# A change to a kernel

A Trainium2 kernel in Tile. Each change is traced through the code before it is run; then its result is given, and at the end why.

## The inputs

From the reference program:

~~~python
kernel_name = 'mk_adj_preln_d2_adj_256_8f8e17'
def setup_inputs(seed: int = 0):
    np.random.seed(seed)
    _w = jnp.asarray
    def _rec_inputs():
        import jax
        import jax.numpy as jnp
        _gk = jax.random.key(seed)
        x = -0.0005207 + 1.001 * jax.random.normal(jax.random.fold_in(_gk, 1), (8, 2048, 256), jnp.float32)
        _w = (1.0 + jnp.arange(2048, dtype=jnp.float32)) ** -0.5
        _w = _w / _w.mean()
        _pij = jnp.clip(0.0078125 * _w[:, None] * _w[None, :], 0.0, 1.0)
        _a = jax.random.uniform(jax.random.fold_in(_gk, 2), (2048, 2048)) < _pij
        adj = _a.astype(jnp.int32)
        return x, adj
    x, adj = _rec_inputs()
    def _L0_gnn_setup():
        import jax, jax.numpy as jnp
        import numpy as np
        import math
        CHUNK = 256
        NUM_HEADS = 4
        EPS = 1e-05
        key = jax.random.key(seed)
        ks = jax.random.split(key, 12)
        B, N, F = (4, 2048, 256)
        x = jax.random.normal(ks[0], (B, N, F), dtype=jnp.float32)
        adj_matrix = jax.random.randint(ks[1], (N, N), 0, 2, dtype=jnp.int32)
        s = 1.0 / math.sqrt(F)
        Wq = jax.random.normal(ks[2], (F, F), dtype=jnp.float32) * s
        bq = jnp.zeros((F,), dtype=jnp.float32)
        Wk = jax.random.normal(ks[3], (F, F), dtype=jnp.float32) * s
        bk = jnp.zeros((F,), dtype=jnp.float32)
        Wv = jax.random.normal(ks[4], (F, F), dtype=jnp.float32) * s
        bv = jnp.zeros((F,), dtype=jnp.float32)
        Wo = jax.random.normal(ks[5], (F, F), dtype=jnp.float32) * s
        bo = jnp.zeros((F,), dtype=jnp.float32)
        gamma = jnp.ones((F,), dtype=jnp.float32)
        beta = jnp.zeros((F,), dtype=jnp.float32)
        return {'x': x, 'adj_matrix': adj_matrix, 'Wq': Wq, 'bq': bq, 'Wk': Wk, 'bk': bk, 'Wv': Wv, 'bv': bv, 'Wo': Wo, 'bo': bo, 'gamma': gamma, 'beta': beta}
    _L0_gnn_all = _L0_gnn_setup()
    _L0_gnn_in = {k: v for k, v in _L0_gnn_all.items() if k in ('Wq', 'bq', 'Wk', 'bk', 'Wv', 'bv', 'Wo', 'bo', 'gamma', 'beta', )}
    del _L0_gnn_all
    def _L1_gnn_setup():
        import jax, jax.numpy as jnp
        import numpy as np
        IN_F = 256
        OUT_F = 256
        ALPHA = 0.01
        NEG_INF = -1000000000.0
        key = jax.random.key(seed)
        k_inp, k_adj, k_W, k_a = jax.random.split(key, 4)
        inp = jax.random.normal(k_inp, (8, 2048, IN_F), dtype=jnp.float32)
        adj = jax.random.randint(k_adj, (2048, 2048), 0, 2, dtype=jnp.int32)
        gain = 1.414
        lim_W = gain * np.sqrt(6.0 / (IN_F + OUT_F))
        W = jax.random.uniform(k_W, (IN_F, OUT_F), minval=-lim_W, maxval=lim_W, dtype=jnp.float32)
        lim_a = gain * np.sqrt(6.0 / (2 * OUT_F + 1))
        a = jax.random.uniform(k_a, (2 * OUT_F, 1), minval=-lim_a, maxval=lim_a, dtype=jnp.float32)
        return {'inp': inp, 'adj': adj, 'W': W, 'a': a}
    _L1_gnn_all = _L1_gnn_setup()
    _L1_gnn_in = {k: v for k, v in _L1_gnn_all.items() if k in ('W', 'a', )}
    del _L1_gnn_all
    return {
        "x": x,
        "adj": adj,
        "L0_gnn_Wq": _L0_gnn_in["Wq"],
        "L0_gnn_bq": _L0_gnn_in["bq"],
        "L0_gnn_Wk": _L0_gnn_in["Wk"],
        "L0_gnn_bk": _L0_gnn_in["bk"],
        "L0_gnn_Wv": _L0_gnn_in["Wv"],
        "L0_gnn_bv": _L0_gnn_in["bv"],
        "L0_gnn_Wo": _L0_gnn_in["Wo"],
        "L0_gnn_bo": _L0_gnn_in["bo"],
        "L0_gnn_gamma": _L0_gnn_in["gamma"],
        "L0_gnn_beta": _L0_gnn_in["beta"],
        "L1_gnn_W": _L1_gnn_in["W"],
        "L1_gnn_a": _L1_gnn_in["a"],
    }
~~~

## The kernel

This version passes the check below. Parts that the changes do not touch are left out, as marked.

~~~python
from contextlib import ExitStack
import concourse.bass as bass
import concourse.tile as tile
from concourse import mybir
from concourse.masks import make_identity
from concourse._compat import with_exitstack
F32 = mybir.dt.float32
BF16 = mybir.dt.bfloat16
I32 = mybir.dt.int32
I8 = mybir.dt.int8
AF = mybir.ActivationFunctionType
ALU = mybir.AluOpType
AX = mybir.AxisListType
PSUM = bass.MemoryType.PSUM
P = 128
# ... lines 16 to 22 left out
def gnn_two_layers(
# ... lines 24 to 35 left out
    gamma: bass.AP,
    beta: bass.AP,
# ... lines 38 to 40 left out
):
    nc = tc.nc
    B, N, F = x.shape
    FC = F // P
    DH = F // HEADS
    Q = P // 4
    NP = HEADS // 2
    NT = N // P
    NB = 512
    TB = NB // P
    NNB = N // NB
# ... lines 52 to 54 left out
    assert F == 256 and DH == 64 and N % NB == 0 and KT == 2
    const = ctx.enter_context(tc.tile_pool(name="const", bufs=1))
    xpool = ctx.enter_context(tc.tile_pool(name="xpool", bufs=2))
    small = ctx.enter_context(tc.tile_pool(name="small", bufs=4))
    ps = ctx.enter_context(tc.tile_pool(name="ps", bufs=2, space=PSUM))
    def ps_s():
        return ps.tile([P, 2, 512], F32, tag="s", name="ps_s")
    def ps_n():
        return ps.tile([P, 512], F32, tag="n", name="ps_n")
    def ps_t():
        return ps.tile([P, 512], F32, tag="t", name="ps_t")
    turn_about = [False, 0]
    def ps_m():
        if turn_about[0]:
            turn_about[1] += 1
# ... lines 70 to 81 stand in the diff
    make_identity(nc, ident)
    ident_b = const.tile([P, P], BF16, name="ident_b")
    nc.vector.tensor_copy(ident_b, ident)
    eps = const.tile([P, 1], F32, name="eps")
    nc.gpsimd.memset(eps, EPS)
    negshift = const.tile([P, 1], F32, name="negshift")
    nc.gpsimd.memset(negshift, -SHIFT)
    ones = const.tile([P, Q], F32, name="ones")
    nc.gpsimd.memset(ones, 1.0)
    wqT = const.tile([P, FC, F], F32, name="wqT")
    wkT = const.tile([P, FC, F], F32, name="wkT")
    wvT = const.tile([P, FC, F], F32, name="wvT")
    woT = const.tile([P, FC, F], F32, name="woT")
    w1s = const.tile([P, FC, F + 2], F32, name="w1s")
    kept = ctx.enter_context(tc.tile_pool(name="kept", bufs=1, space=bass.MemoryType.DRAM))
    bound_d = [kept.tile([P, NT, NB], I8, name=f"bound_d{nb}") for nb in range(NNB)]
    bounds, bounds1 = {}, {}
    def bound_tile():
        return xpool.tile([P, NT, NB], I8, tag="bound", name="bound", bufs=2)
# ... lines 101 to 104 left out
    def store_bounds(nb):
        nc.sync.dma_start(bound_d[nb], bounds[nb])
    lone = const.tile([P, NT], F32, name="lone")
    missing = const.tile([P, NT, 2], F32, name="missing")
    g = const.tile([P, NT, F + 1], F32, name="g")
    nc.gpsimd.memset(g[:, :, F:F + 1], 1.0)
    def row(src):
        return bass.AP(tensor=src.tensor, offset=src.offset, ap=[[0, P], [1, F]])
    def row_bcast(src, name):
        t = const.tile([P, F], F32, name=name)
        nc.sync.dma_start(t, row(src))
        return t
    def column(src, name):
        t = const.tile([P, FC], F32, name=name)
        nc.sync.dma_start(t, src.rearrange("(c p) -> p c", p=P))
        return t
    def load_x(b, nb, tag, bufs):
        t = xpool.tile([P, TB, F], F32, tag=tag, name=tag, bufs=bufs)
        nc.sync.dma_start(t, x[b, nb * NB:(nb + 1) * NB, :].rearrange("(t p) f -> p t f", p=P))
        return t
    def hn_tile(name="hn"):
        return work.tile([P, 2, F], F32, tag="hn", name=name, bufs=5)
    def first(piece):
        piece.kind = "first"
        return piece
    def pe(piece):
        piece.kind = "pe"
        return piece
# ... lines 133 to 136 left out
    def load_output_weight(w):
        raw = hn_tile("raw")
        for c in range(FC):
# ... lines 140 to 145 left out
    def turn_weight(raw, wT):
        pt = ps_m()
        for di in range(FC):
            for do in range(FC):
                k = di * FC + do
                nc.tensor.transpose(pt[:, k * P:(k + 1) * P], raw[:, do, di * P:(di + 1) * P], ident)
        nc.vector.tensor_copy(wT.rearrange("p c f -> p (c f)"), pt)
    HALF = N // 2
    def load_rows(t, half):
        rows = xpool.tile([P, HALF], I32, tag="x", name="rows", bufs=NNB)
        nc.sync.dma_start(rows, adj[t * P:(t + 1) * P, half * HALF:(half + 1) * HALF])
        return rows
    def missing_of(rows, t, half):
        z = work.tile([P, HALF], BF16, tag="hn", name="z", bufs=5)
        nc.vector.tensor_scalar(
            z, rows, 0.0, 0.0, op0=ALU.is_equal, op1=ALU.add, accum_out=missing[:, t, half:half + 1]
        )
        return z
    def turn_missing(z):
        pt = ps.tile([P, 8, P], BF16, tag="t", name="ps_z")
        for k in range(8):
            nc.tensor.transpose(pt[:, k, :], z[:, k * P:(k + 1) * P], ident_b)
        return pt
    def keep_bounds(pt, t, half):
        nc.scalar.activation(
            bounds[t // TB][:, half * 8:(half + 1) * 8, (t % TB) * P:(t % TB + 1) * P], pt, AF.Copy,
            scale=-2.0 * CLIP * SC, bias=CLIP * SC,
        )
    def find_lone():
        nc.vector.tensor_reduce(lone, missing, AX.X, ALU.add)
        nc.vector.tensor_scalar(lone, lone, float(N), None, op0=ALU.is_equal)
    def adjacency(nb):
        got = {}
        parts = [(nb * TB + i, half) for i in range(TB) for half in range(2)]
        def load(i):
            got[i] = load_rows(*parts[i])
        def find(i):
            got[i] = missing_of(got[i], *parts[i])
        def turn(i):
            got[i] = turn_missing(got[i])
        def keep(i):
# ... lines 187 to 198 stand in the diff
        return todo
    def norm_stats(t4, mv, tiles):
        for t in tiles:
            stats = small.tile([P, 6], F32, tag="stats", name="stats")
            nc.vector.bn_stats(stats, t4[:, t, :])
            nc.vector.bn_aggr(mv[:, t, :], stats)
    def norm_power(mv, rn):
        nc.scalar.activation(rn[:, 0, :], mv[:, :, 1], AF.Ln, bias=eps)
        nc.scalar.activation(rn[:, 0, :], rn[:, 0, :], AF.Exp, scale=-0.5)
    def norm_shift(mv, rn):
        nc.vector.scalar_tensor_tensor(
            rn[:, 1, :], mv[:, :, 0], -1.0, rn[:, 0, :], op0=ALU.mult, op1=ALU.mult
        )
    def norm_tiles(tag, bufs):
        mv = small.tile([P, TB, 2], F32, tag="mv", name="mv")
        rn = small.tile([P, 2, TB], F32, tag=tag, name=tag, bufs=bufs)
        return mv, rn
    def normed(t4, rn, t2):
        hn = hn_tile()
        for i in range(2):
            t = 2 * t2 + i
            nc.scalar.activation(
                hn[:, i, :], t4[:, t, :], AF.Relu, bias=rn[:, 1, t:t + 1], scale=rn[:, 0, t:t + 1]
            )
        return hn
    def transposed(hns, c):
        pt = ps_m()
        for t in range(TB):
            nc.tensor.transpose(pt[:, t * P:(t + 1) * P], hns[t // 2][:, t % 2, c * P:(c + 1) * P], ident)
        return pt
    class Projection:
# ... lines 230 to 236 stand in the diff
            if tiles[0] == 0:
                self.mv[nb], self.rn[nb] = norm_tiles("krn", 2 * NNB)
            norm_stats(self.x[nb], self.mv[nb], tiles)
        def power(self, nb):
            norm_power(self.mv[nb], self.rn[nb])
        def shift(self, nb):
            norm_shift(self.mv[nb], self.rn[nb])
        def norm(self, nb, t2):
            self.hns.setdefault(nb, []).append(normed(self.x[nb], self.rn[nb], t2))
        def turn(self, nb, c):
            self.put(nb, c)
            self.take(nb, c)
# ... lines 249 to 260 stand in the diff
        def qk(self, nb, part=None, bank=ps_m):
            cols = slice(nb * NB, (nb + 1) * NB)
            for i, (w, b_c, dst) in enumerate(((wqT, bq_c, self.q), (wkT, bk_c, self.k))):
                for do in range(FC) if part in (None, i) else ():
                    pp = bank()
                    for di in range(FC):
                        nc.tensor.matmul(
                            pp, w[:, di, do * P:(do + 1) * P], self.hT[nb][:, di, :],
                            start=di == 0, stop=di == FC - 1,
                        )
                    nc.scalar.activation(dst[do][:, cols], pp, AF.Identity, bias=b_c[:, do:do + 1])
        def values(self, nb):
            if self.v is None:
                self.v = work.tile([P, NT, F], F32, tag="v", name="v", bufs=1)
            for t2 in range(TB // 2):
                pp = ps_m()
                for i in range(2):
                    t = 2 * t2 + i
                    for di in range(FC):
                        nc.tensor.matmul(
                            pp[:, i * F:(i + 1) * F], self.hT[nb][:, di, t * P:(t + 1) * P], wvT[:, di, :],
                            start=di == 0, stop=di == FC - 1,
                        )
                t0 = nb * TB + 2 * t2
                nc.vector.tensor_tensor(
                    self.v[:, t0:t0 + 2, :], pp.rearrange("p (i f) -> p i f", i=2),
                    bv_r[:, None, :].to_broadcast([P, 2, F]), op=ALU.add,
                )
    SYNC = mybir.DependencyInfo(mybir.DependencyClass.Sync, mybir.DependencyReason.DATA)
    def fence(before, after):
        nop = nc.sync.nop()
        for x in before:
            tc.add_manual_dep(nop.ins, x.ins.name, SYNC, reason="both write one bank of PSUM")
        for x in after:
            tc.add_manual_dep(x.ins, nop.ins.name, SYNC, reason="both write one bank of PSUM")
    class Attention:
        STEPS = [(nb, j) for nb in range(NNB) for j in range(NCH)]
        ORDER = [(0, 1), (0, 0), (1, 1), (1, 0)]
        def __init__(self, proj):
            self.q, self.k, self.v = proj.q, proj.k, proj.v
            self.before, self.rest = {}, ()
            self.s, self.e, self.both, self.num, self.total, self.rz, self.prod, self.ctxT = ({} for _ in range(8))
        def logits(self, n, o, kt):
            nb, j = self.STEPS[n]
            p, i = self.ORDER[o]
            rows = slice(i * DH, (i + 1) * DH)
            if kt == 0:
                self.s[n, o] = ps_s()
# ... lines 309 to 314 left out
        def values(self, n, half, c, kt):
            nb, j = self.STEPS[n]
            rows = slice(half * DH, (half + 1) * DH)
            started = (n, c) in self.num
            if not started:
                self.num[n, c] = ps_n()
            made = []
            for h in range(HEADS):
                p, i = divmod(h, 2)
                at = h * DH + c * Q
                made.append(nc.tensor.matmul(
                    self.num[n, c][h * Q:(h + 1) * Q, :], self.v[rows, j * KT + kt, at:at + Q],
                    self.e[n, p][rows, i * KT + kt, :],
                    start=not started, stop=half == (1 if c else 0) and kt == KT - 1,
                ))
            return made
        def sums(self, n, half):
# ... lines 332 to 354 left out
        def add(self, n, p):
            self.both[n, p] = work.tile([P, 2, NB], F32, tag="both", name="both")
            e = self.e[n, p].rearrange("p (i k) q -> p k i q", k=KT)
            nc.gpsimd.tensor_tensor(self.both[n, p], e[:, 0], e[:, 1], op=ALU.add)
# ... lines 359 to 377 left out
        def begin(self, f, pieces=()):
            self.run(pieces, "first")
            if self.has(f - 3):
                made = {}
                for kt in range(KT):
                    for half, c in ((0, 0), (1, 1)):
                        made.setdefault(c, []).extend(self.values(f - 3, half, c, kt))
                for c in range(2):
                    fence(self.before.pop((f - 3, c)), made[c])
            if self.has(f - 1):
                self.clip(f - 1, 0)
            if self.has(f - 3):
                self.invert(f - 3)
            if self.has(f - 2):
                self.exponentials(f - 2, 3)
            if self.has(f - 1):
                self.exponentials(f - 1, 0)
            self.run(pieces, "pe")
            if self.has(f - 1):
                for kt in range(KT):
                    self.logits(f - 1, 1, kt)
                    self.logits(f - 1, 2, kt)
            if self.has(f - 3):
                self.scale(f - 3, 0)
                self.scale(f - 3, 1)
            if self.has(f - 2):
                self.add(f - 2, 1)
            if self.has(f - 3):
                self.gather(f - 3)
            self.rest = pieces
        def end(self, f, pieces=()):
# ... lines 409 to 416 left out
            if self.has(f - 2):
                made = {}
                for kt in range(KT):
                    for half, c in ((0, 1), (1, 0)):
                        made.setdefault(c, []).extend(self.values(f - 2, half, c, kt))
# ... lines 422 to 425 left out
            if self.has(f - 2):
                sums = self.sums(f - 2, 1)
# ... lines 428 to 431 left out
            self.run(pieces, None)
            self.run(pieces, "pe")
            if self.has(f - 2):
                fence(sums, self.sums(f - 2, 0))
            if self.has(f):
                self.logits(f, 0, 1)
            if self.has(f - 1):
                self.clip(f - 1, 3)
                self.add(f - 1, 0)
        @staticmethod
        def run(pieces, kind):
            for piece in pieces:
                if getattr(piece, "kind", None) == kind:
                    piece()
    class Between:
        def __init__(self, nb, proj, attention, sd, sums):
            self.nb, self.proj, self.attention, self.sd, self.sums = nb, proj, attention, sd, sums
            self.hn0, self.pp, self.hns = {}, {}, []
        def load(self):
            self.x4 = load_x(self.proj.b, self.nb, "x", NNB)
        def residual(self, t2):
            self.hn0[t2] = normed(self.x4, self.proj.rn[self.nb], t2)
        def output(self, t2):
            ctxT = self.attention.ctxT[self.nb]
            pp = self.pp[t2] = ps_m()
            for i in range(2):
                t = 2 * t2 + i
                for c in range(FC):
                    nc.tensor.matmul(
                        pp[:, i * F:(i + 1) * F], ctxT[:, c, t * P:(t + 1) * P], woT[:, c, :],
                        start=c == 0, stop=c == FC - 1,
                    )
        def take(self, t2):
            if t2 == 0:
                self.o4 = work.tile([P, TB, F], F32, tag="o4", name="o4", bufs=1)
                self.mv, self.rn = norm_tiles("rn", 4)
            nc.vector.tensor_tensor(
                self.o4[:, 2 * t2:2 * t2 + 2, :], self.pp[t2].rearrange("p (i f) -> p i f", i=2),
                self.hn0[t2], op=ALU.add,
            )
        def bias(self, t2):
            hn = self.hn0[t2]
            nc.vector.tensor_tensor(hn, hn, bo_r[:, None, :].to_broadcast([P, 2, F]), op=ALU.add)
        def stats(self, tiles):
            norm_stats(self.o4, self.mv, tiles)
        def power(self):
            norm_power(self.mv, self.rn)
        def shift(self):
            norm_shift(self.mv, self.rn)
        def scaled(self, tiles):
            for t in tiles:
                o = self.o4[:, t, :]
# ... lines 484 to 499 stand in the diff
            norm_stats(self.x4, self.mv1, tiles)
        def power1(self):
            norm_power(self.mv1, self.rn1)
        def shift1(self):
            norm_shift(self.mv1, self.rn1)
# ... lines 505 to 516 stand in the diff
            for di in range(FC):
                nc.tensor.matmul(
                    pp[:, 0:F + 2], self.hT[:, di, t * P:(t + 1) * P], w1s[:, di, :],
                    start=di == 0, stop=di == FC - 1,
                )
        def keep(self, t):
            pp = self.pp[t]
# ... lines 524 to 564 stand in the diff
            self.b, self.blocks, self.sd, self.sums = b, blocks, sd, sums
            self.src = {}
            self.cd = small.tile([P, 2, NT], F32, tag="cd", name="cd", bufs=2)
        def mean(self):
            hsum = self.hsum
            pm = ps_m()[:, 0:F]
            for c in range(FC):
                nc.tensor.matmul(
                    pm, hsum[:, c:c + 1].to_broadcast([P, P]), w1s[:, c, 0:F], start=c == 0, stop=c == FC - 1
                )
            self.average = work.tile([P, F], F32, tag="mean", name="mean", bufs=1)
            nc.scalar.activation(self.average, pm, AF.Relu, scale=1.0 / N)
        def total(self):
            hsum = self.hsum = small.tile([P, FC], F32, tag="hsum", name="hsum", bufs=1)
            nc.vector.tensor_reduce(hsum, self.sums.rearrange("p n c -> p c n"), AX.X, ALU.add)
        def targets(self, t0=0, t1=NT):
            d = self.sd[:, 1, t0:t1]
            nc.scalar.activation(self.cd[:, 0, t0:t1], d, AF.Exp)
            nc.scalar.activation(self.cd[:, 1, t0:t1], d, AF.Exp, scale=SLOPE, bias=negshift)
        def sources(self, nb):
            pt = ps_m() if nb < 2 or nb % 2 else ps_s()[:, 0, :]
            for i in range(TB):
                t = TB * nb + i
                nc.tensor.transpose(
                    pt[:, i * P:(i + 1) * P], self.sd[:, 0, t:t + 1].to_broadcast([P, P]), ident
                )
            self.src[nb] = work.tile([P, NB], F32, tag="hn", name="src", bufs=5)
            nc.scalar.activation(self.src[nb], pt, AF.Exp, scale=1.0 - SLOPE, bias=negshift)
        def weights(self, nb, j4):
            w = work.tile([P, 4, NB], F32, tag="e", name="w", bufs=5)
            for i in range(4):
                j = 4 * j4 + i
                nc.vector.tensor_scalar(
                    w[:, i, :], self.src[nb], self.cd[:, 0, j:j + 1], self.cd[:, 1, j:j + 1],
                    op0=ALU.mult, op1=ALU.max,
                )
                if i % 2:
                    two = w[:, i - 1:i + 1, :]
                    nc.vector.scalar_tensor_tensor(
                        two, bounds1[nb][:, j - 1:j + 1, :], 0.0, two, op0=ALU.is_gt, op1=ALU.mult
                    )
            return w
        def accumulators(self, nb):
            if nb % 2 == 0:
                return [a[:, i, :] for a in (ps_s(), ps_s()) for i in range(2)]
            return [ps_n(), ps_t(), ps_n(), ps_t()]
        def products(self, accs, w, j4):
            pairs = [(i, t) for i in range(4) for t in range(TB)]
            if 4 * j4 + 4 == NT:
                pairs = [(i, t) for t in range(TB) for i in range(4)]
            for i, t in pairs:
                j = 4 * j4 + i
                nc.tensor.matmul(
                    accs[t][:, 0:F + 1], w[:, i, t * P:(t + 1) * P], g[:, j, :],
                    start=j == 0, stop=j == NT - 1,
                )
        def finish(self, nb, accs, store=False):
            x4 = self.blocks[nb].x4
            for t in range(TB):
                acc = accs[t]
                rz = small.tile([P, 1], F32, tag="rz1", name="rz1")
                nc.vector.tensor_scalar(rz, acc[:, F:F + 1], 1e-37, None, op0=ALU.max)
                nc.vector.reciprocal(rz, rz)
                r = work.tile([P, F], F32, tag="r", name="r")
                nc.scalar.activation(r, acc[:, 0:F], AF.Relu, scale=rz)
                nc.vector.scalar_tensor_tensor(
                    r, self.average, lone[:, nb * TB + t:nb * TB + t + 1], r, op0=ALU.mult, op1=ALU.add
                )
                nc.gpsimd.tensor_tensor(x4[:, t, :], x4[:, t, :], r, op=ALU.add)
                if store:
                    at = (nb * TB + t) * P
                    nc.sync.dma_start(out[self.b, at:at + P, :], x4[:, t, :])
        def store(self, nb):
            nc.sync.dma_start(
                out[self.b, nb * NB:(nb + 1) * NB, :].rearrange("(t p) f -> p t f", p=P), self.blocks[nb].x4
            )
    E = mybir.EngineType
    ctx.enter_context(tc.manual_schedule(engines={E.PE, E.DVE, E.Activation, E.Pool, E.SP}))
    STEPS = len(Attention.STEPS)
    STEPS2 = 2 * STEPS
    HALVES = STEPS2 + 6
    PER = STEPS2 // NNB
# ... lines 647 to 655 left out
    proj.load(1)
    nearest = [(t, half) for t in range(TB) for half in range(2)]
    rows = {i: load_rows(*nearest[i]) for i in range(4)}
    proj.stats(0, range(TB))
    proj.power(0)
    for name, wT in (("q", wqT), ("k", wkT), ("v", wvT)):
        turn_weight(raws[name], wT)
    proj.shift(0)
# ... lines 664 to 669 left out
    gamma_r = row_bcast(gamma, "gamma_r")
    beta_r = row_bcast(beta, "beta_r")
    found = {i: missing_of(rows.pop(i), *nearest[i]) for i in range(2)}
    bounds[0] = bound_tile()
    proj.stats(1, range(TB))
    proj.power(1)
    proj.shift(1)
    for nb in range(NNB):
        for i in (2 * nb, 2 * nb + 1):
            keep_bounds(turn_missing(found.pop(i)), *nearest[i])
            if i + 4 < len(nearest):
                rows[i + 4] = load_rows(*nearest[i + 4])
        if nb + 1 < NNB:
            proj.norm(nb + 1, 0)
        proj.qk(nb, bank=ps_h)
        if nb + 1 < NNB:
            proj.norm(nb + 1, 1)
            for i in (2 * nb + 2, 2 * nb + 3):
                found[i] = missing_of(rows.pop(i), *nearest[i])
            if nb + 2 < NNB:
                proj.load(nb + 2)
            proj.turn(nb + 1, 0)
            proj.turn(nb + 1, 1)
            if nb + 2 < NNB:
                proj.stats(nb + 2, range(TB))
                proj.power(nb + 2)
                proj.shift(nb + 2)
        proj.values(nb)
    def layer1_weight():
        nc.sync.dma_start(w1s[:, :, 0:F], w1.rearrange("(c p) f -> p c f", p=P))
    def layer1_vector(i):
        a_r = work.tile([P, F], F32, tag="r", name="a_r")
        nc.sync.dma_start(a_r, row(a1[i * F:(i + 1) * F, 0]))
        prod = hn_tile("prod")
        for c in range(FC):
            nc.vector.scalar_tensor_tensor(
                prod[:, c, :], w1s[:, c, 0:F], 1.0, a_r, op0=ALU.mult, op1=ALU.mult,
                accum_out=w1s[:, c, F + i:F + i + 1],
            )
    once = {
        1: [lambda: raws.update(o=load_output_weight(wo)), layer1_weight],
        2: [lambda: store_bounds(0)],
        5: [pe(lambda: turn_weight(raws["o"], woT))],
        6: [lambda: layer1_vector(0)],
        7: [lambda: layer1_vector(1)],
        HALVES - PER: [find_lone],
    }
    for nb in range(1, NNB):
        for n, pieces in sorted(adjacency(nb).items()):
# ... lines 719 to 736 stand in the diff
        ws, accs = {}, {}
# ... lines 738 to 748 stand in the diff
        if b == 0:
# ... lines 750 to 791 stand in the diff
                for piece in todo.pop(n):
                    piece()
        for f in range(2, STEPS + 3):
# ... lines 795 to 817 stand in the diff
        last.take(1)
# ... lines 819 to 843 stand in the diff
        if ahead:
            ahead.norm(3, 0)
            ahead.norm(3, 1)
            ahead.qk(2)
        last.norm1(0)
# ... lines 849 to 866 stand in the diff
            one.targets()
# ... lines 868 to 887 stand in the diff
                one.sources(nb + 1)
            one.products(accs[nb], ws.pop(i), j4)
            if j4 == 0 and nb > 0:
                one.finish(nb - 1, accs[nb - 1])
            if j4 == 0 and nb > 0 and nb + 1 < NNB:
                fetch(bounds1, nb + 1)
            if ahead and (nb, j4) == (NNB - 1, 0):
# ... lines 895 to 917 stand in the diff
]
def kernel(**inputs):
    import numpy as _np
    import concourse.bacc as _bacc
    import concourse.tile as _tile
    from concourse import mybir as _mybir
    from concourse.bass_utils import run_bass_kernel_spmd as _run
    nc = _bacc.Bacc("TRN2", target_bir_lowering=False, num_devices=1)
    arrays, args = {}, []
    for name in _INS:
        a = _np.ascontiguousarray(inputs[name])
        arrays[f"in_{name}_dram"] = a
        args.append(nc.dram_tensor(f"in_{name}_dram", a.shape, _mybir.dt.from_np(a.dtype), kind="ExternalInput").ap())
    shape = tuple(arrays["in_x_dram"].shape)
    args.append(nc.dram_tensor("out_0_dram", shape, F32, kind="ExternalOutput").ap())
# ... lines 933 to 936 left out
~~~

## The check

Each version is built for the chip and then run in the instruction-level simulator with its race detector on. The run must end, and the outputs must be finite and agree with the reference within bounds. A version can fail by a data race, a semaphore race, a deadlock, NaN or inf, wrong values, a read of memory that it has not written, or a refusal by the build. The simulator fills memory that was never written with NaN and refuses most reads of bytes that still belong to an earlier tile. Tile gives a tile its slot at its first write; tiles of one tag take their slots in the order in which the code first writes them, while other ready work may be reordered; a deadlock over slots is found when the kernel is built.

## Change 1, to the kernel above

~~~diff
--- before.py
+++ after.py
@@ -70,12 +70,8 @@
             if turn_about[1] % 2:
                 return ps_n()
         return ps_t()
-    halves = []
     def ps_h():
-        if not halves:
-            t = ps_s()
-            halves.extend([t[:, 0, :], t[:, 1, :]])
-        return halves.pop(0)
+        return ps_s()[:, 0, :]
     nc.scalar.preload_act_table_set("natural_log_exp_and_others")
     work = ctx.enter_context(tc.tile_pool(name="work", bufs=2, reuse_waits="tile"))
     ident = const.tile([P, P], F32, name="ident")
@@ -187,12 +183,13 @@
             if i == 0:
                 bounds[nb] = bound_tile()
             keep_bounds(got.pop(i), *parts[i])
-        loads = [-2, -1, 3, 4, 6, 8, 10, 12]
-        turns = [3, 4, 6, 8, 10, 12, 14, 15]
+        loads = [-3, -2, 1, 2, 5, 6, 9, 10]
+        finds = [0, 1, 2, 3, 8, 9, 10, 11]
+        turns = [2, 2, 4, 4, 10, 10, 12, 12]
         todo = {}
-        for i, (l, t) in enumerate(zip(loads, turns)):
+        for i, (l, f, t) in enumerate(zip(loads, finds, turns)):
             todo.setdefault(l, []).append(lambda i=i: load(i))
-            todo.setdefault(t - 1, []).append(lambda i=i: find(i))
+            todo.setdefault(f, []).append(lambda i=i: find(i))
             todo.setdefault(t, []).append(pe(lambda i=i: turn(i)))
             todo.setdefault(t + 1, []).append(first(lambda i=i: keep(i)))
         todo.setdefault(17, []).append(lambda: store_bounds(nb))
@@ -230,7 +227,7 @@
         def __init__(self, b):
             self.b = b
             self.q = self.k = self.v = None
-            self.x, self.mv, self.rn, self.hns, self.hT = {}, {}, {}, {}, {}
+            self.x, self.mv, self.rn, self.hns, self.hT, self.pt = ({} for _ in range(6))
         def load(self, nb):
             self.x[nb] = load_x(self.b, nb, "xp", 2)
         def stats(self, nb, tiles):
@@ -249,12 +246,12 @@
         def put(self, nb, c):
             if c == 0:
                 self.hT[nb] = work.tile([P, FC, NB], F32, tag="hT", name="hT")
-            self.pt = transposed(self.hns[nb], c)
+            self.pt[c] = transposed(self.hns[nb], c)
         def take(self, nb, c):
             if c == 0:
-                nc.vector.tensor_copy(self.hT[nb][:, 0, :], self.pt)
+                nc.vector.tensor_copy(self.hT[nb][:, 0, :], self.pt.pop(c))
             else:
-                nc.scalar.activation(self.hT[nb][:, 1, :], self.pt, AF.Copy)
+                nc.scalar.activation(self.hT[nb][:, 1, :], self.pt.pop(c), AF.Copy)
         def tiles(self):
             self.q = [work.tile([P, N], F32, tag=f"q{i}", name=f"q{i}", bufs=1) for i in range(NP)]
             self.k = [work.tile([P, N], F32, tag=f"k{i}", name=f"k{i}", bufs=1) for i in range(NP)]
@@ -484,16 +481,15 @@
                 nc.scalar.activation(
                     o, o, AF.Identity, bias=self.rn[:, 1, t:t + 1], scale=self.rn[:, 0, t:t + 1]
                 )
-        def gamma(self):
-            nc.vector.tensor_tensor(
-                self.o4, self.o4, gamma_r[:, None, :].to_broadcast([P, TB, F]), op=ALU.mult
-            )
-        def beta(self):
-            nc.vector.tensor_tensor(
-                self.x4, self.x4, beta_r[:, None, :].to_broadcast([P, TB, F]), op=ALU.add
-            )
-        def add(self):
-            nc.vector.tensor_tensor(self.x4, self.x4, self.o4, op=ALU.add)
+        def gamma(self, t2):
+            o = self.o4[:, 2 * t2:2 * t2 + 2, :]
+            nc.vector.tensor_tensor(o, o, gamma_r[:, None, :].to_broadcast([P, 2, F]), op=ALU.mult)
+        def beta(self, t2):
+            x2 = self.x4[:, 2 * t2:2 * t2 + 2, :]
+            nc.vector.tensor_tensor(x2, x2, beta_r[:, None, :].to_broadcast([P, 2, F]), op=ALU.add)
+        def add(self, t2):
+            two = slice(2 * t2, 2 * t2 + 2)
+            nc.vector.tensor_tensor(self.x4[:, two, :], self.x4[:, two, :], self.o4[:, two, :], op=ALU.add)
         def stats1(self, tiles):
             if tiles[0] == 0:
                 self.mv1, self.rn1 = norm_tiles("rn", 4)
@@ -505,12 +501,13 @@
         def norm1(self, t2):
             self.hns.append(normed(self.x4, self.rn1, t2))
         def turn1(self, c):
-            self.pt = transposed(self.hns, c)
+            self.pt = getattr(self, "pt", {})
+            self.pt[c] = transposed(self.hns, c)
         def keep1(self, c):
             if c == 0:
                 self.hT = work.tile([P, FC, NB], F32, tag="hT", name="hT")
             nc.scalar.activation(
-                self.hT[:, c, :], self.pt, AF.Copy, accum_out=self.sums[:, self.nb, c:c + 1]
+                self.hT[:, c, :], self.pt.pop(c), AF.Copy, accum_out=self.sums[:, self.nb, c:c + 1]
             )
         def values(self, t):
             pp = self.pp[t] = ps_m()
@@ -524,41 +521,55 @@
             at = self.nb * TB + t
             nc.scalar.activation(g[:, at, 0:F], pp[:, 0:F], AF.Copy)
             nc.vector.tensor_copy(self.sd[:, :, at], pp[:, F:F + 2])
+        def ends(self, part):
+            if part == 0:
+                self.turn1(0)
+                self.keep1(0)
+                self.turn1(1)
+                self.keep1(1)
+            else:
+                for t in range(TB):
+                    self.values(t)
+                    self.keep(t)
         def beside(self):
+            late = self.nb == NNB - 2
             todo = {
-                -1: [self.load],
-                1: [lambda: self.residual(0)],
-                2: [lambda: self.residual(1)],
-                3: [lambda: self.bias(0)],
-                4: [lambda: self.bias(1)],
-                5: [self.beta],
-                6: [pe(lambda: self.output(0))],
-                7: [first(lambda: self.take(0)), pe(lambda: self.output(1))],
-                8: [first(lambda: self.take(1))],
-                9: [lambda: self.stats(range(0, 2))],
-                10: [lambda: self.stats(range(2, 4))],
-                11: [self.power],
-                12: [self.shift],
-                13: [lambda: self.scaled(range(0, 2))],
-                14: [lambda: self.scaled(range(2, 4))],
-                15: [self.gamma],
-                16: [self.add],
-                17: [lambda: self.stats1(range(0, 2))],
-                18: [lambda: self.stats1(range(2, 4))],
-                19: [self.power1],
-                20: [self.shift1],
+                -3: [self.load],
+                -1: [lambda: self.residual(0)],
+                0: [lambda: self.residual(1)],
+                1: [lambda: self.bias(0)],
+                2: [lambda: self.bias(1)],
+                6: [pe(lambda: self.output(0)), pe(lambda: self.output(1))],
+                7: [first(lambda: self.take(0)), first(lambda: self.take(1))],
+                8: [lambda: self.beta(0)],
+                13: [self.power],
+                14: [self.shift, lambda: self.beta(1)],
+                15: [lambda: self.scaled(range(0, 2))],
+                16: [lambda: self.scaled(range(2, 4))],
             }
-            if self.nb < NNB - 2:
-                todo.update({
-                    21: [lambda: self.norm1(0)],
-                    22: [lambda: self.norm1(1)],
-                    24: [pe(lambda: self.turn1(0))],
-                    25: [first(lambda: self.keep1(0)), pe(lambda: self.turn1(1))],
-                    26: [first(lambda: self.keep1(1))],
-                })
+            for t in range(TB):
+                todo[9 + t] = [lambda t=t: self.stats([t])]
+            def at(n, *pieces):
+                todo.setdefault(n, []).extend(pieces)
+            for t2 in range(2):
+                at(18 + t2, lambda t2=t2: self.gamma(t2))
+                at(20 + t2, lambda t2=t2: self.add(t2))
+            if late:
+                return todo
+            m = 28 if self.nb == 0 else 26
+            for t in range(TB):
+                at(m + t, lambda t=t: self.stats1([t]))
+            at(m + 4, self.power1)
+            at(m + 5, self.shift1)
+            at(m + 6, lambda: self.norm1(0))
+            at(m + 7, lambda: self.norm1(1))
+            if self.nb == 0:
+                for c in range(FC):
+                    at(36, pe(lambda c=c: self.turn1(c)))
+                    at(37, first(lambda c=c: self.keep1(c)))
                 for t in range(TB):
-                    todo.setdefault(26 + t, []).append(pe(lambda t=t: self.values(t)))
-                    todo.setdefault(27 + t, []).append(first(lambda t=t: self.keep(t)))
+                    at(40 + t // 2 * 2, pe(lambda t=t: self.values(t)))
+                    at(41 + t // 2 * 2, first(lambda t=t: self.keep(t)))
             return todo
     class Layer1:
         def __init__(self, b, blocks, sd, sums):
@@ -719,18 +730,18 @@
             once.setdefault(max((nb - 1) * PER + n, 0), []).extend(pieces)
     for piece in once.pop(0):
         piece()
-    stored = []
     projs = {0: proj, 1: Projection(1)}
     att = Attention(proj)
     att.begin(0)
     att.end(0)
     att.begin(1)
     att.end(1)
+    unfinished = None
     for b in range(B):
         sd = small.tile([P, 2, NT], F32, tag="sd", name="sd", bufs=2)
         sums = small.tile([P, NNB, FC], F32, tag="sums", name="sums", bufs=2)
         blocks = [Between(nb, projs[b], att, sd, sums) for nb in range(NNB)]
-        mid, last = blocks[NNB - 2:]
+        low, mid, last = blocks[NNB - 3:]
         ahead = projs.get(b + 1)
         one = Layer1(b, blocks, sd, sums)
         pieces1 = [(nb, j4) for nb in range(NNB) for j4 in range(NT // 4)]
@@ -738,11 +749,12 @@
         todo = {}
         def at(n, *pieces):
             todo.setdefault(n, []).extend(pieces)
+        def weights(i):
+            ws[i] = one.weights(*pieces1[i])
         def early(i):
             one.products(accs[0], ws.pop(i), i)
         def fetch(of, nb):
             of[nb] = fetch_bounds(nb)
-        at(5, *stored)
         for nb in range(NNB - 1):
             for n, pieces in blocks[nb].beside().items():
                 at((nb + 1) * PER + n, *pieces)
@@ -750,42 +762,41 @@
             for n, pieces in once.items():
                 at(n, *pieces)
             for nb in range(NNB):
-                n = 12 * nb + 8
-                at(n - 5, lambda nb=nb: ahead.load(nb))
-                at(n, lambda nb=nb: ahead.stats(nb, range(0, 2)))
-                at(n + 1, lambda nb=nb: ahead.stats(nb, range(2, 4)))
-                at(n + 2, lambda nb=nb: ahead.power(nb))
-                at(n + 3, lambda nb=nb: ahead.shift(nb))
+                n = 12 * nb + 5
+                at(n - 2, lambda nb=nb: ahead.load(nb))
+                for t in range(TB):
+                    at(n + t, lambda nb=nb, t=t: ahead.stats(nb, [t]))
+                at(n + 4, lambda nb=nb: ahead.power(nb))
+                at(n + 5, lambda nb=nb: ahead.shift(nb))
         else:
-            at(5, lambda: fetch(bounds, 1))
-            at(PER + 3, lambda: fetch(bounds, 2))
-            at(2 * PER + 3, lambda: fetch(bounds, 3))
-        at(3 * PER + 3, lambda: fetch(bounds1, 0))
+            at(6, lambda: fetch(bounds, 1))
+            at(PER + 4, lambda: fetch(bounds, 2))
+            at(2 * PER + 4, lambda: fetch(bounds, 3))
+        at(3 * PER + 4, lambda: fetch(bounds1, 0))
         at(STEPS2 + 2, lambda: fetch(bounds1, 1))
-        at(STEPS2 - 8, last.load)
-        at(STEPS2 - 5, lambda: last.residual(0))
-        at(STEPS2 - 4, lambda: last.residual(1))
-        at(STEPS2 - 3, lambda: last.bias(0))
-        at(STEPS2 - 2, lambda: last.bias(1))
-        at(STEPS2 + 3, last.beta)
+        at(STEPS2 - 6, last.load)
+        at(STEPS2 - 1, lambda: last.residual(0))
+        at(STEPS2, lambda: last.residual(1))
+        at(STEPS2 + 1, lambda: last.bias(0))
+        at(STEPS2 + 2, lambda: last.bias(1))
+        at(STEPS2 + 3, lambda: last.beta(0))
+        at(STEPS2 + 4, lambda: last.beta(1))
+        at(STEPS2 + 2, pe(lambda: low.turn1(0)), pe(lambda: low.turn1(1)))
+        at(STEPS2 + 3, first(lambda: low.keep1(0)), first(lambda: low.keep1(1)))
         if ahead:
             at(STEPS2 - 14, lambda: ahead.load(0))
             at(STEPS2 - 13, lambda: ahead.load(1))
             at(STEPS2 - 11, lambda: ahead.norm(0, 0))
             at(STEPS2 - 10, lambda: ahead.norm(0, 1))
-            at(STEPS2 - 2, pe(lambda: ahead.put(0, 0)))
-            at(STEPS2 - 1, first(lambda: ahead.take(0, 0)), pe(lambda: ahead.put(0, 1)))
-            at(STEPS2, first(lambda: ahead.take(0, 1)))
+            for c in range(FC):
+                at(STEPS2 - 2, pe(lambda c=c: ahead.put(0, c)))
+                at(STEPS2 - 1, first(lambda c=c: ahead.take(0, c)))
             at(STEPS2 + 2, pe(lambda: ahead.tiles()), pe(lambda: ahead.qk(0, 0, ps_h)), lambda: ahead.norm(1, 0))
             at(STEPS2 + 3, pe(lambda: ahead.qk(0, 1, ps_h)), lambda: ahead.norm(1, 1))
         else:
-            at(STEPS2 + 1, lambda: one.targets(0, 2 * TB))
-            at(STEPS2 + 2, pe(lambda: one.sources(0)))
-            def begin1():
-                accs[0] = one.accumulators(0)
-                ws[0] = one.weights(0, 0)
-                early(0)
-            at(STEPS2 + 3, pe(begin1))
+            at(STEPS2 - 1, lambda: one.targets(0, TB))
+            at(STEPS2, pe(lambda: one.sources(0)))
+            at(STEPS2 + 3, lambda: weights(0))
         turn_about[0] = False
         for n in sorted(todo):
             if n < 4:
@@ -795,23 +806,26 @@
             if f == STEPS + 2:
                 turn_about[0] = True
             att.begin(f, todo.pop(2 * f, []))
+            if unfinished:
+                unfinished()
+                unfinished = None
             att.end(f, todo.pop(2 * f + 1, []))
         assert not todo
         if ahead:
             ahead.load(2)
             ahead.turn(1, 0)
             ahead.turn(1, 1)
+        low.ends(1)
+        mid.stats1(range(TB))
+        mid.power1()
+        mid.shift1()
+        if ahead:
+            ahead.values(0)
+        else:
+            accs[0] = one.accumulators(0)
+            early(0)
         mid.norm1(0)
         mid.norm1(1)
-        if ahead:
-            ahead.values(0)
-        else:
-            ws[1] = one.weights(0, 1)
-            early(1)
-        mid.turn1(0)
-        mid.keep1(0)
-        mid.turn1(1)
-        mid.keep1(1)
         last.output(0)
         last.output(1)
         last.take(0)
@@ -819,25 +833,31 @@
         if ahead:
             ahead.norm(2, 0)
             ahead.norm(2, 1)
-            ahead.load(3)
-        for t in range(TB):
-            mid.values(t)
-            mid.keep(t)
+        else:
+            one.targets(TB, 2 * TB)
+            weights(1)
+        mid.ends(0)
         if ahead:
             ahead.qk(1)
         else:
-            one.targets(2 * TB, 3 * TB)
-            ws[2] = one.weights(0, 2)
+            early(1)
         last.stats(range(TB))
         last.power()
         last.shift()
         last.scaled(range(TB))
-        if ahead:
+        mid.ends(1)
+        if ahead:
+            ahead.load(3)
             ahead.turn(2, 0)
             ahead.turn(2, 1)
             ahead.values(1)
-        last.gamma()
-        last.add()
+        else:
+            one.targets(2 * TB, 3 * TB)
+            weights(2)
+            early(2)
+        for t2 in range(2):
+            last.gamma(t2)
+            last.add(t2)
         last.stats1(range(TB))
         last.power1()
         last.shift1()
@@ -849,18 +869,11 @@
         last.norm1(1)
         if ahead:
             ahead.values(2)
-        else:
-            early(2)
-        last.turn1(0)
-        last.keep1(0)
-        last.turn1(1)
-        last.keep1(1)
+        last.ends(0)
         if ahead:
             ahead.turn(3, 0)
             ahead.turn(3, 1)
-        for t in range(TB):
-            last.values(t)
-            last.keep(t)
+        last.ends(1)
         one.total()
         if ahead:
             ahead.qk(3, 0)
@@ -868,20 +881,22 @@
             one.sources(0)
             one.sources(1)
             ahead.qk(3, 1)
-            ws[0] = one.weights(0, 0)
+            weights(0)
             one.mean()
+            weights(1)
             ahead.values(3)
         else:
             one.targets(3 * TB, NT)
             one.sources(1)
-            ws[3] = one.weights(0, 3)
+            weights(3)
             one.mean()
+            weights(4)
         far = projs[b + 2] = Projection(b + 2) if b + 2 < B else None
         for i, (nb, j4) in enumerate(pieces1):
             if not ahead and i < 3:
                 continue
-            if i + 1 < len(pieces1):
-                ws[i + 1] = one.weights(*pieces1[i + 1])
+            if i + 2 < len(pieces1):
+                weights(i + 2)
             if nb not in accs:
                 accs[nb] = one.accumulators(nb)
             if j4 == 1 and nb + 1 < NNB and nb + 1 not in one.src:
@@ -895,23 +910,27 @@
                 fetch(bounds, 0)
             if j4 == 1 and nb > 0:
                 one.store(nb - 1)
-            if far and j4 == 1:
-                far.load(nb)
-            if far and j4 == 2:
-                far.stats(nb, range(TB))
-                far.power(nb)
-            if far and j4 == 3:
-                far.shift(nb)
-            if ahead and i == len(pieces1) - 3:
+            if far and i in (0, 2, 5, 8):
+                far.load((0, 2, 5, 8).index(i))
+            if far and i in (1, 3, 6, 9):
+                n = (1, 3, 6, 9).index(i)
+                far.stats(n, range(TB))
+                far.power(n)
+                far.shift(n)
+            if ahead and i == len(pieces1) - 4:
                 att = Attention(ahead)
                 att.begin(0)
                 att.end(0)
+            if ahead and i == len(pieces1) - 3:
+                att.begin(1)
             if ahead and i == len(pieces1) - 2:
-                att.begin(1)
-        if ahead:
-            att.end(1)
-        one.finish(NNB - 1, accs[NNB - 1], store=not ahead)
-        stored = [lambda one=one: one.store(NNB - 1)]
+                att.end(1)
+        if ahead:
+            def unfinished(one=one, acc=accs[NNB - 1]):
+                one.finish(NNB - 1, acc)
+                one.store(NNB - 1)
+        else:
+            one.finish(NNB - 1, accs[NNB - 1], store=True)
 _INS = [
     "x", "adj", "L0_gnn_Wq", "L0_gnn_bq", "L0_gnn_Wk", "L0_gnn_bk", "L0_gnn_Wv", "L0_gnn_bv",
     "L0_gnn_Wo", "L0_gnn_bo", "L0_gnn_gamma", "L0_gnn_beta", "L1_gnn_W", "L1_gnn_a",
~~~

### Trace

1. Hunks in order.
- `ps_h`: each call now takes its own "s" tile and uses bank half 0; before, two calls shared one tile.
- `adjacency`: new `loads`, `finds`, `turns`; touches tags "x", "hn", "t", "bound".
- `Projection`: `self.pt` becomes a dict keyed by `c`.
- `gamma`, `beta`, `add`: split per `t2`; touch `o4`, `x4`.
- `turn1`, `keep1`: `pt` dict; `keep1(0)` still creates an "hT" tile.
- `ends`, `beside`: new step numbers; block 1's turn is taken out of `beside`.
- Batch loop: `low`, `weights`, `unfinished`; `low.turn1`/`low.keep1` at `STEPS2 + 2`/`STEPS2 + 3`; `ahead.put` paired.
- Tail: `low.ends(1)`, later `mid` norm and turn, `weights(i + 2)`, attention start one piece earlier, last `finish` deferred into the next batch.

2. Constants. N = 2048, NB = 512, so NNB = 4, TB = 4, NT = 16. `j * KT + kt` indexes NT with KT = 2; with `j` in range(NCH) covering NT this gives NCH = 8 (its defining line is left out). Then STEPS = 32, STEPS2 = 64, PER = 16, and steps run to 69.

3. `adjacency`, first trips. Is every `find` before its `turn`? Piece 0: load -3, find 0, turn 2, keep 3. Piece 3: load 2, find 3, turn 4. Piece 4: load 5, find 8, turn 10. Piece 7: load 10, find 11, turn 12. At `find(1)` and `load(2)` (both step 1) the loop over `i` appends the find first. Closed by `todo.setdefault(f, []).append(lambda i=i: find(i))`.

4. Two "t" tiles are now written in one step, and the tag has two slots. Would a third `ps_t` user fall between them and their keeps? In batch 0 turns are at 2, 4, 10, 12, 18, 20, 26, 28, 34, 36, 42, 44; `turn_weight` for `wo` at 5 runs as "pe" after the keeps, which are `first`. `output` pairs are at 22, 38, 54; block 0's `turn1` at 52, values at 56 and 58; `put` at 62; `low.turn1` at 66. None coincide. The bank used by `sums` is left out, so only these users are established.

5. Tag "x", four slots. Block loads are at 13, 29, 45 and 58. Rows of block 3's mask run from 29 to 43 with at most two live beside two `x4` tiles: four. The third `x4` comes at 45 and the fourth at 58, after the last rows are consumed at 43. It fits.

6. Tag "hn", five slots. Step 19: two residual tiles and two `z`, four. Step 51: residuals of block 2 (47, 48) and two normed tiles, four; `turn1` at 52 releases two. For the last batch, step 65: `src[0]`, two residuals and two of `low.norm1`, exactly five; `low.turn1` at 66 releases two. It fits.

7. Tag "o4", one slot: block 0 takes it at 23 and its `add(1)` is at 37; block 1 at 39 to 53; block 2 at 55 to 69; `last.take(0)` follows the loop. It fits.

8. `ps_h` at 66 in a batch with `ahead`: the "pe" pieces of `begin(33)` run after `exponentials(31, 3)`; step 32 does not exist, so no further logits tile is asked for. Each `pp` is read at once by `nc.scalar.activation(dst[do][:, cols], pp, ...)`. Two slots suffice.

9. Tag "hT". Tiles are made by `work.tile([P, FC, NB], F32, tag="hT", name="hT")` with no `bufs`, so the pool's `bufs=2` applies. Block 0: `keep1` at 53, values at 56 and 58, so that slot is free by 59. Batch 0 then writes:
- step 63: `ahead.take(0, 0)` writes `ahead.hT[0]`. Readers: `qk(0, ...)` at 66 and 67, and `ahead.values(0)` after the loop.
- step 67: `low.keep1(0)` writes `low.hT`. Readers: `low.values(t)`, only inside `low.ends(1)` after the loop.
Both slots are taken at the end of step 67.

10. After the loop the code order is `ahead.load(2)`, `ahead.turn(1, 0)`, `ahead.turn(1, 1)`, `low.ends(1)`, the `mid` stats, `ahead.values(0)`. `ahead.turn(1, 0)` runs `self.hT[1] = work.tile(... tag="hT" ...)` and `nc.vector.tensor_copy(self.hT[nb][:, 0, :], self.pt.pop(c))`, the first write of a third "hT" tile. Is either earlier tile released by then? `ahead.hT[0]` waits for `ahead.values(0)`, written later; `low.hT` waits for `low.values(3)`, also written later. No slot is free at this write in code order.

11. Could the PE run ahead, finish the `low.values` matmuls and so free the slot? The engines are under `tc.manual_schedule(engines={E.PE, E.DVE, E.Activation, E.Pool, E.SP})`, so each engine is taken to keep its written order.
- DVE: stands at the copy into `hT[1][:, 0, :]`, waiting for a slot.
- Activation: stands at `nc.scalar.activation(self.hT[nb][:, 1, :], self.pt.pop(c), AF.Copy)`, which writes the same tile without a slot.
- PE: the two sets of transposes can finish. `turn_about[0]` is True from f = 34, so `ps_m` alternates "n" and "t", two slots each. The two `pt` tiles hold one of each, unread. `low.values(0)` and `low.values(1)` can take at most the other two.
- `low.values(2)` needs a slot freed by one of the `pt` copies or by `low.keep(0)`. The latter is `nc.scalar.activation(g[:, at, 0:F], ...)` and `nc.vector.tensor_copy(self.sd[:, :, at], ...)`, both behind the blocked copies.

12. The cycle is complete: the copy into `ahead.hT[1]` needs `low.hT` released; that needs the matmuls of `low.values(2)` and `low.values(3)`; those need PSUM slots released by the very copies that are blocked, or by keeps behind them. The other slot, `ahead.hT[0]`, needs `ahead.values(0)`, which is after `low.ends(1)` on the PE. Both escapes lead back to the same instruction.

13. Does the old order explain the two slots? There `mid.keep1(0)` came after `ahead.values(0)`, and no block kept an "hT" tile unread across `ahead.turn(1, 0)`. Block 1's values ended inside `beside`, at 32 + 29 with keeps to 62. The earlier `low.keep1` combined with the later `low.ends(1)` is the new overlap.

14. Remaining places. `weights(i + 2)` keeps three "e" tiles live of five; at i = 14 two remain beside the new attention's. `accs[2]` is finished at i = 12 before `att.begin(0)`, by `if j4 == 0 and nb > 0: one.finish(...)`. `unfinished` binds `one` and `acc` as defaults and runs before `att.end(2)`, whose `values` first asks for `ps_n`; `begin(2)` has no f - 3. `self.pt` in `turn1` is created by `getattr(self, "pt", {})` before `keep1` pops it. These close.

15. Weighing. The only fault found is the third live "hT" tile at the end of batch 0's loop. It does not depend on timing, since written order on PE, DVE and Activation fixes it, and a slot deadlock is found when the kernel is built, before any numbers exist. The forecast is a deadlock over the "hT" slots at `ahead.turn(1, 0)`.

Verdict before the run: it deadlocks (chance of passing: 4 in 100).

### Result

The version deadlocked.

~~~text
DeadlockException: Deadlock detected!
Tile xp_4948 (needed by I-4949, InstDMACopy from kernel.py::119) is waiting for a slot of tag 'xp' (without tag= or offset=, a tile's tag is its name) of pool 'xpool' (bufs=2); all of that tag's slots are held by xp_4564, xp_4724.
Tile hT_4566 (needed by I-4578, InstActivation from kernel.py::254) is waiting for a slot of tag 'hT' (without tag= or offset=, a tile's tag is its name) of pool 'work' (bufs=2); all of that tag's slots are held by hT_4228, hT_4485.
Tile ps_t_4589 (needed by I-4590, InstMatmult from kernel.py::515) is waiting for a slot of tag 't' of pool 'ps' (bufs=2); all of that tag's slots are held by ps_t_4567, ps_t_4579.
If the tiles on a line above must be live at the same time, raise bufs= for their tag or give some of them another tag.
  line 952, in kernel: with _tile.TileContext(nc) as tc:
~~~

## Trying a fix

Steps 9 to 12 found it: hT_4566 is `ahead.hT[1]`, hT_4228 and hT_4485 are `ahead.hT[0]` and `low.hT`; ps_t_4589 is `low.values(2)`. The xp_4948 line is a consequence. A repair must release `low.hT` before `ahead.turn(1, 0)`; moving `low.ends(1)` adds no memory.

~~~diff
--- before.py
+++ after.py
@@ -812,9 +812,9 @@
             att.end(f, todo.pop(2 * f + 1, []))
         assert not todo
+        low.ends(1)
         if ahead:
             ahead.load(2)
             ahead.turn(1, 0)
             ahead.turn(1, 1)
-        low.ends(1)
         mid.stats1(range(TB))
         mid.power1()
~~~

`low.values(3)` now precedes the first write of `ahead.hT[1]`, so two "hT" tiles are live there. Later pairs are `hT[1]` with `mid.hT`, `hT[1]` with `hT[2]`, and `last.hT` with `hT[3]`; each older tile is read out first. Two turns and four values still take six `ps_m` tiles, so later parity stays. The main risk is a second fault hidden in the tail or in a left-out line. Chance of passing: 84 in 100.

The patched version passed the check.

The run confirms that the patch cures the fault; it was not run on a chip. "must release `low.hT` before" is too narrow: reading out `ahead.hT[0]` first, or a third "hT" slot if SBUF has room, would break the same cycle. Given up is running block 1's values behind the two transposes of `ahead.turn(1, ...)`. The rest of the change stays; its hunks were not tested alone.

## Why change 1 failed

The rule comes from the message and the code: a tag's slot is reused only after its holder's last reader, and, as step 11 assumed, `manual_schedule` keeps each engine in written order. Before the change block 1's values ended inside `beside`, so its "hT" tile had been read out before `ahead.turn(1, 0)` asked for one.

On a chip. The build stops while the instructions are being ordered, so no program exists and nothing reaches a chip.

The trace in hindsight. The forecast of the deadlock was right. Steps 9 to 12 decided it: two "hT" tiles with readers still to come, a third asked for by `ahead.turn(1, 0)`, and PE stopping at `low.values(2)` for a "t" slot. The message's "hT" and "t" lines agree with that cycle.

The last sentence of step 13 is wrong about `low.keep1`: the change moved block 1's `keep1(0)` later, from step 57 to step 67. The overlap is new because its values moved further still, past `ahead.turn(1, 0)`.

Step 2 (NCH) and step 4 (`sums`) rest on left-out lines. Step 11 rested on an assumed meaning of `manual_schedule`, which the reported cycle supports. The message names the activation as the waiter; it neither confirms nor refutes that DVE also stood at its copy. The patched version passed, so no second fault showed behind the first.

To carry over. When a reorder moves a tile's fill, its readers or another allocation of its tag, list every live tile of that tag at each allocation that now falls between the fill and the last reader, then check whether the readers can still run with the PSUM slots held by the blocked copies.
